# A change to a kernel

A Trainium2 kernel in Tile for eight cores. Each change is traced through the code before it is run; then its result is given, and at the end why.

## The inputs

From the reference program:

~~~python
kernel_name = 'mk_adaln_d1_jaxref_r8_b2aa2c'
~~~

The reference program's inputs, by name, type and shape, before any split over the cores:

~~~text
L0_attn_x: bfloat16 [32, 256, 128]
L0_attn_W_qkv: bfloat16 [3072, 128]
L0_attn_b_qkv: bfloat16 [3072]
L0_attn_W_o: bfloat16 [128, 1024]
L0_attn_b_o: bfloat16 [128]
L0_ffn_gate_weight: bfloat16 [32, 128]
L0_ffn_gate_bias: bfloat16 [32]
L0_ffn_w_gate: bfloat16 [32, 128, 64]
L0_ffn_w_up: bfloat16 [32, 128, 64]
L0_ffn_w_down: bfloat16 [32, 64, 128]
L0_ffn_shared_w_gate: bfloat16 [128, 64]
L0_ffn_shared_w_up: bfloat16 [128, 64]
L0_ffn_shared_w_down: bfloat16 [64, 128]
L0_ffn_anchor_w_gate: bfloat16 [16, 128, 32]
L0_ffn_anchor_w_up: bfloat16 [16, 128, 32]
L0_ffn_anchor_w_down: bfloat16 [16, 32, 128]
L0_c: bfloat16 [32, 128]
L0_wmod: bfloat16 [128, 768]
~~~

## The kernel

This version passes the check below. Parts that the changes do not touch are left out, as marked.

~~~python
from contextlib import ExitStack
from concourse import mybir
from concourse.kernels.custom_comms.mesh import tile_mesh_allgather_device
F32 = mybir.dt.float32
BF16 = mybir.dt.bfloat16
ACT = mybir.ActivationFunctionType
ALU = mybir.AluOpType
AX = mybir.AxisListType
NEG = -1.0e30
def input_shard_spec():
    ax = ("core_a", "core_b", "hbm")
    return {"L0_attn_x": (ax, None, None), "L0_c": (ax, None)}
def kernel(tc, ins, outs):
    nc = tc.nc
    x, out = ins["L0_attn_x"], outs[0]
    rg = [list(range(8))]
    V, A, G = nc.vector, nc.scalar, nc.gpsimd
    def mm(o, lhsT, rhs, start, stop):
        nc.tensor.matmul(o, lhsT=lhsT, rhs=rhs, start=start, stop=stop, skip_group_check=True)
    es = ExitStack()
    with es:
        cp = es.enter_context(tc.sbuf_pool(name="const", bufs=1))
        wk = es.enter_context(tc.sbuf_pool(name="work", bufs=2))
        pt = es.enter_context(tc.sbuf_pool(name="pt", bufs=4))
        def ct(shape, dt, name):
            return cp.tile(shape, dt, name=name)
        X = ct([128, 8, 128], BF16, "X")
        xv = x.rearrange("b (p k) d -> p b (k d)", k=2)
        Xv = X[:].rearrange("p (b k) d -> p b (k d)", k=2)
        c4 = ct([4, 128], BF16, "c4")
        nc.scalar.dma_start(out=c4[:], in_=ins["L0_c"][:, :])
        A.preload_act_table_set("natural_log_exp_and_others")
# ... lines 33 to 36 left out
        wsrc = ins["L0_attn_W_qkv"].rearrange("(j p c) D -> p j (c D)", p=128, c=3)
# ... lines 38 to 42 left out
        cwB = ct([128, 20, 1024], BF16, "cwB")
        brow = cwB[0:1, 0:3].rearrange("o a b -> o (a b)")
# ... lines 45 to 53 left out
        nc.sync.dma_start(
            out=gb16[:],
            in_=ins["L0_ffn_gate_bias"].rearrange("(o e) -> o e", o=1).to_broadcast([128, 32]),
        )
        ones = ct([128, 128], BF16, "ones")
        V.memset(ones[:], 1.0)
        ident = ct([128, 128], BF16, "ident")
        G.memset(ident[:], 1.0)
        G.affine_select(
            out=ident[:], in_=ident[:], pattern=[[1, 128]], compare_op=ALU.is_equal,
            fill=0.0, base=0, channel_multiplier=-1,
        )
        eps1 = ct([128, 1], F32, "eps1")
        V.memset(eps1[:], 1e-5)
        eps2 = ct([128, 1], F32, "eps2")
        V.memset(eps2[:], 1.1920929e-07)
        mhalf = ct([128, 4], F32, "mhalf")
        V.memset(mhalf[:], -0.5)
        one = ct([128, 1], F32, "one")
        V.memset(one[:], 1.0)
        mean = ct([128, 128], BF16, "mean")
        V.memset(mean[:], 1.0 / 128)
        maskM = ct([128, 4, 128], BF16, "maskM")
        G.memset(maskM[:], 0.0)
        G.affine_select(
            out=maskM[:], in_=maskM[:], pattern=[[0, 4], [1, 128]], compare_op=ALU.is_ge,
            fill=NEG, base=0, channel_multiplier=-1,
        )
        WqT = ct([128, 8, 128], BF16, "WqT")
        WkT = ct([128, 8, 128], BF16, "WkT")
        WvT = ct([128, 8, 128], BF16, "WvT")
        wvf = WvT[:].rearrange("p a b -> p (a b)")
        WoTb = ct([128, 4, 8, 128], BF16, "WoTb")
        bcol = ct([128, 8], BF16, "bcol")
        bv = ct([128, 1024], BF16, "bv")
        G.memset(bv[:], 0.0)
        sel = ct([128, 128], BF16, "sel")
        V.memset(sel[:], 0.0)
        V.memset(sel[0:1, :], 1.0)
        mod = ct([128, 6, 4], F32, "mod")
        gaB = ct([128, 4, 128], BF16, "gaB")
        bob = ct([1, 4, 128], BF16, "bob")
        dgb = ct([128, 4, 128], BF16, "dgb")
        gwT = ct([128, 32], BF16, "gwT")
        nT = ct([128, 1024], BF16, "nT")
        qes = ExitStack()
        qkp = qes.enter_context(tc.sbuf_pool(name="qkp", bufs=1))
        qT = qkp.tile([128, 8, 1024], BF16, name="qT")
        kT = qkp.tile([128, 8, 1024], BF16, name="kT")
        X1 = ct([128, 8, 128], F32, "X1")
        h2T = ct([128, 1024], BF16, "h2T")
        cwT = ct([48, 1024], BF16, "cwT")
        outS = ct([128, 8, 128], BF16, "outS")
        cwd = nc.dram_tensor("cwd", [48, 1024], BF16)
        wg = ct([128, 42 * 64], BF16, "wg")
        wu = ct([128, 42 * 64], BF16, "wu")
        wd = ct([128, 21, 128], BF16, "wd")
        mps = es.enter_context(tc.psum_pool(name="mps", bufs=2))
        mcur = [mps]
        es2 = ExitStack()
        vps = es2.enter_context(tc.psum_pool(name="vps", bufs=1))
        def mtile(shape, dt, name="m"):
            return mcur[0].tile(shape, dt, name=name, tag="m")
        def rsqrt_act(o, i, scale, eps):
            A.activation(o, i, ACT.Ln, bias=eps, scale=scale)
            A.activation(o, o, ACT.Exp, scale=-0.5)
        scT = ct([128, 2, 4], BF16, "scT")
        def warm(n):
            ps = vps.tile([128, 4, 128], F32, name="vp")
            for _ in range(n):
                mm(ps[:], ones[:], ones[:].unsqueeze(1).to_broadcast([128, 4, 128]), True, True)
        def mod_a():
            cps = mtile([128, 4], BF16)
            nc.tensor.transpose(cps[:], c4[:], ident[0:4, 0:4])
            sg = wk.tile([128, 4], F32, name="sg")
            A.activation(sg[:], cps[:], ACT.Exp, scale=-1.0)
            V.tensor_scalar(sg[:], sg[:], 1.0, None, ALU.add)
            V.reciprocal(sg[:], sg[:])
            scf = wk.tile([128, 4], F32, name="scf")
            V.tensor_tensor(scf[:], sg[:], cps[:], ALU.mult)
            V.tensor_copy(scT[:, 0], scf[:])
            V.tensor_tensor(scT[:, 1], scf[:], scT[:, 0], ALU.subtract)
        def mod_b():
            mp = mtile([128, 6, 4], F32)
            for j in range(6):
                for v in range(2):
                    mm(mp[:, j], wmod[:, j * 128:(j + 1) * 128], scT[:, v], j == 0 and v == 0, v == 1)
            V.tensor_copy(mod[:], mp[:])
            cv = mod[:].rearrange("p (a c) b -> p a c b", a=2)[:, :, 1]
            V.tensor_scalar(cv, cv, 1.0, None, ALU.add)
        woT = ct([128, 8, 128], BF16, "woT")
        def wo_gate(b):
            G.tensor_tensor(bob[:, b], borow[:], gaB[0:1, b], ALU.mult)
# ... lines 147 to 152 stand in the diff
            V.tensor_scalar(sgn[:], gv, 0.0, 2.0, ALU.is_ge, ALU.mult)
# ... lines 154 to 182 stand in the diff
                V.bn_stats(st[:, k], X[:, 2 * b + k])
# ... lines 184 to 218 stand in the diff
            tp = mtile([128, 4, 128], BF16)
            for j in range(4):
                nc.tensor.transpose(tp[:, j], Wn[:, 4 * g + j, c * 128:(c + 1) * 128], ident[:])
            dst = W[:, 4 * g:4 * g + 4]
            if eng is A:
                A.copy(dst, tp[:])
            else:
                eng.tensor_copy(dst, tp[:])
        def bias_prep():
            tp = mtile([128, 8], BF16)
# ... lines 229 to 279 stand in the diff
                sm = d["sm"] = pt.tile([128, 8], F32, name="sm")
                P0 = d["P0"] = pt.tile([128, 4, 256], BF16, name="P0")
                for i in range(4):
                    A.activation(P0[:, i].rearrange("p (a q) -> p a q", a=2), d["sA"][:, 0:2, i], ACT.Exp,
                                 bias=d["nA"][:, i:i + 1], accum_out=sm[:, i:i + 1])
            else:
                sm = d["sm"]
                P1 = d["P1"] = pt.tile([128, 4, 128], BF16, name="P1")
                for i in range(4):
                    A.activation(P1[:, i], d["sB"][:, i], ACT.Exp, bias=d["nB"][:, i:i + 1],
                                 accum_out=sm[:, 4 + i:5 + i])
        def values(u):
            b, g, par = units[u]
            vp = vps.tile([128, 2, 256], F32, name="vp")
            vc = (2 * g + par) * 256
            t0 = b * 256
            for _ in range(1 if u < 13 else 3):
                mm(vp[:], ones[:], ones[:].unsqueeze(1).to_broadcast([128, 4, 128]), True, True)
            mm(vp[:], sel[:], bv[:, vc:vc + 256].unsqueeze(1).to_broadcast([128, 2, 256]), True, False)
            for k in range(2):
                mm(vp[:, k], nT[:, t0 + k * 128:t0 + k * 128 + 128], wvf[:, vc:vc + 256], False, True)
            st_[u]["vp"] = vp
        def vscale(u):
            d = st_[u]
            r = pt.tile([128, 8], F32, name="r")
            V.reciprocal(r[:], d["sm"][:])
            Vs = pt.tile([128, 8, 64], BF16, name="Vs")
            V.tensor_tensor(Vs[:], d["vp"][:].rearrange("p k (i d) -> p (k i) d", d=64),
# ... lines 308 to 314 stand in the diff
            zp = mtile([128, 2, 256], F32)
            for par, uu in ((0, u - 1), (1, u)):
                P = slice(par * 64, par * 64 + 64)
                d = st_[uu]
                for j in range(2):
# ... lines 320 to 331 stand in the diff
                mm(yp[:, k], ident[:], X[:, 2 * b + k], k == 0, False)
# ... lines 333 to 341 stand in the diff
            for k in range(2):
# ... lines 343 to 379 stand in the diff
            V.tensor_tensor(scf, s[:], gb16[:].unsqueeze(1).to_broadcast([128, 4, 32]), ALU.add)
            m8 = wk.tile([128, 4, 4, 8], F32, name="m8")
            for k in range(4):
# ... lines 383 to 394 stand in the diff
            V.tensor_tensor(pen[:], gs[:, :, 0:4], gm[:, :, 1:2].to_broadcast([128, 4, 4]), ALU.is_ge)
            V.tensor_scalar(pen[:], pen[:], -1.0, 1.0e30, ALU.add, ALU.mult)
            msk = wk.tile([128, 4, 4, 8], F32, name="msk")
            mskf = msk[:].rearrange("p k a b -> p k (a b)")
# ... lines 399 to 431 stand in the diff
            for m0 in range(0, 16, 4):
# ... lines 433 to 438 stand in the diff
                                  in_=av[e].unsqueeze(0).to_broadcast([32, 4, 512]))
        def moe_weights():
            V.tensor_copy(wg[0:1, 0:1], nT[0:1, 0:1])
            V.tensor_copy(wu[0:1, 0:1], nT[0:1, 0:1])
            V.tensor_copy(wd[0:1, 0:16, 0:1], nT[0:1, 0:16].unsqueeze(2))
            for t, n in ((wg, "gate"), (wu, "up")):
                nc.sync.dma_start(out=t[:, 0:2048].rearrange("h (e i) -> h e i", i=64),
                                  in_=ins["L0_ffn_w_" + n].rearrange("e h i -> h e i"))
                nc.sync.dma_start(out=t[:, 2048:2560].rearrange("h (e i) -> h e i", i=32),
                                  in_=ins["L0_ffn_anchor_w_" + n].rearrange("e h i -> h e i"))
                nc.sync.dma_start(out=t[:, 2560:2624], in_=ins["L0_ffn_shared_w_" + n][:, :])
            nc.sync.dma_start(out=wd[:, 0:16],
                              in_=ins["L0_ffn_w_down"].rearrange("(m e) i h -> (e i) m h", e=2))
# ... lines 452 to 489 stand in the diff
            warm(3)
            qk(0, 0, 0)
            qk(0, 0, 1)
            qk(0, 1, 0)
            qk(0, 1, 1)
            mcur[0] = mps
        spA = es2.enter_context(tc.psum_pool(name="spA", bufs=2, reuse_waits="tile"))
        spB = es2.enter_context(tc.psum_pool(name="spB", bufs=1, reuse_waits="tile"))
# ... lines 498 to 555 stand in the diff
            tile_mesh_allgather_device(tc, every[c][:], mine, "R p f -> S p R f", replica_groups=rg)
            for r in range(8):
                nc.sync.dma_start(
                    out=out[4 * r + 2 * c:4 * r + 2 * c + 2].rearrange("b (p k) d -> p b (k d)", k=2),
                    in_=every[c][:, r].rearrange("p (b a) -> p b a", b=2))
        lw = es.enter_context(tc.sbuf_pool(name="lw", bufs=6, reuse_waits="tile"))
        with tc.psum_pool(name="gup", bufs=2, reuse_waits="tile") as gp, tc.psum_pool(
                name="uup", bufs=3, reuse_waits="tile") as up, tc.psum_pool(
# ... lines 564 to 623 stand in the diff
~~~

## The check

Each version is built for the chip and then run in the instruction-level simulator with its race detector on. The run must end, and the outputs must be finite and agree with the reference within bounds. A version can fail by a data race, a semaphore race, a deadlock, NaN or inf, wrong values, a read of memory that it has not written, or a refusal by the build. The simulator fills memory that was never written with NaN and refuses most reads of bytes that still belong to an earlier tile. Tile gives a tile its slot at its first write; tiles of one tag take their slots in the order in which the code first writes them, while other ready work may be reordered; a deadlock over slots is found when the kernel is built.

## Change 1, to the kernel above

~~~diff
--- before.py
+++ after.py
@@ -147,6 +147,7 @@
             V.tensor_tensor(WoTb[:, b], woT[:],
                             gaB[:, b].unsqueeze(1).to_broadcast([128, 8, 128]), ALU.mult)
         def gates():
+            yield ("V", .6, "")
             gv = mod[:].rearrange("p (a c) b -> p a c b", a=2)[:, :, 2]
             gc = ct([128, 2, 4], F32, "gc")
             sgn = ct([128, 2, 4], F32, "sgn")
@@ -154,29 +155,35 @@
             V.tensor_scalar(sgn[:], sgn[:], -1.0, None, ALU.add)
             V.tensor_tensor(gc[:], gv, sgn[:], ALU.mult)
             V.scalar_tensor_tensor(gc[:], gc[:], 0.25, sgn[:], ALU.max, ALU.mult)
+            yield ("G", 3.0, "")
             dga = ct([128, 4, 128], BF16, "dga")
             for b in range(4):
                 G.tensor_scalar(dga[:, b], ident[:], gc[:, 0, b:b + 1], 1.0, ALU.mult, ALU.mult)
-            yield
-            yield
-            yield 2
+            for b in range(4):
+                G.tensor_scalar(dgb[:, b], ident[:], gc[:, 1, b:b + 1], 1.0, ALU.mult, ALU.mult)
+            yield ("P", .27, "a")
             gp = mtile([128, 4, 128], F32)
             mm(gp[:], ones[:], dga[:], True, True)
+            yield ("A", .48, "f")
             A.copy(gaB[:], gp[:])
-            for b in range(4):
-                G.tensor_scalar(dgb[:, b], ident[:], gc[:, 1, b:b + 1], 1.0, ALU.mult, ALU.mult)
-            yield 2
+            yield ("P", .55, "a")
             tp = mtile([128, 8, 128], BF16)
             for j in range(8):
                 nc.tensor.transpose(tp[:, j], Won[:, j * 128:(j + 1) * 128], ident[:])
+            yield ("A", .9, "f")
             A.copy(woT[:], tp[:])
-            yield
-            wo_gate(0)
+            yield ("P", .05, "a")
             tp = mtile([128, 32], BF16)
             nc.tensor.transpose(tp[:], gwn[:], ident[0:32, 0:32])
+            yield ("V", .1, "f")
             V.tensor_copy(gwT[:], tp[:])
+            for b in range(4):
+                yield ("V", .62, "")
+                wo_gate(b)
         def ln1(b):
             late = b >= 2
+            E = G if late else V
+            yield ("V", .6, "")
             st = wk.tile([128, 2, 6], F32, name="st")
             mv = wk.tile([128, 2, 2], F32, name="mv")
             for k in range(2):
@@ -184,35 +191,35 @@
             for k in range(2):
                 V.bn_aggr(mv[:, k], st[:, k])
             rs = wk.tile([128, 2], F32, name="rs")
+            xh = wk.tile([128, 2, 128], BF16, name="xh")
+            yield ("G" if late else "V", 2.6 if late else 1.1, "")
             if late:
                 G.tensor_scalar(rs[:], mv[:, :, 1], 1e-5, 1.0, ALU.add, ALU.mult)
                 G.tensor_tensor(rs[:], rs[:], mhalf[:, 0:2], ALU.pow)
             else:
                 rsqrt_act(rs[:], mv[:, :, 1], 1.0, eps1[:])
-            xh = wk.tile([128, 2, 128], BF16, name="xh")
-            for k in range(2):
-                (G if late else V).tensor_scalar(xh[:, k], X[:, 2 * b + k], mv[:, k, 0:1], rs[:, k:k + 1],
-                                                 ALU.subtract, ALU.mult)
-            yield
-            if late:
-                yield
-                yield 2
+            for k in range(2):
+                E.tensor_scalar(xh[:, k], X[:, 2 * b + k], mv[:, k, 0:1], rs[:, k:k + 1],
+                                ALU.subtract, ALU.mult)
+            yield ("P", .14, "a")
             tp = mtile([128, 2, 128], BF16)
             for k in range(2):
                 nc.tensor.transpose(tp[:, k], xh[:, k], ident[:])
             hT = wk.tile([128, 256], BF16, name="hT")
             hq = wk.tile([128, 256], BF16, name="hq")
+            yield ("V", .32, "f")
             V.tensor_scalar(hT[:], tp[:].rearrange("p k t -> p (k t)"), mod[:, 1, b:b + 1], mod[:, 0, b:b + 1],
                             ALU.mult, ALU.add)
-            (G if late else V).tensor_tensor(hq[:], hT[:], hT[:], ALU.mult)
-            yield
-            if late:
-                yield 2
+            yield ("G", .65, "") if late else ("V", .2, "")
+            E.tensor_tensor(hq[:], hT[:], hT[:], ALU.mult)
+            yield ("P", .14, "a")
             sq = mtile([128, 256], F32)
             mm(sq[:], mean[:], hq[:], True, True)
             rr = wk.tile([128, 256], F32, name="rr")
+            yield ("A", .8, "f")
             rsqrt_act(rr[:], sq[:], 1.0, eps2[:])
-            (G if late else V).tensor_tensor(
+            yield ("G", .65, "") if late else ("V", .34, "")
+            E.tensor_tensor(
                 nT[:, b * 256:b * 256 + 256].rearrange("f (p k) -> f k p", k=2),
                 hT[:].rearrange("f (k p) -> f k p", k=2), rr[:].rearrange("f (k p) -> f k p", k=2), ALU.mult)
         def w_prep(c, W, g, eng):
@@ -229,51 +236,64 @@
             nc.tensor.transpose(tp[:], b8[:].rearrange("j (p c) -> j c p", c=3)[:, 1], ident[0:8, 0:8])
             V.tensor_copy(bcol[:], tp[:])
         def wv_prep(g):
+            yield ("P", .27, "a")
             tp = mtile([128, 4, 128], BF16)
             for j in range(4):
                 nc.tensor.transpose(tp[:, j], Wn[:, 4 * g + j, 256:384], ident[:])
+            yield ("V", .33, "f")
             wv = wvf.rearrange("p (g par j d) -> p g par j d", g=2, par=2, j=4)
             tv = tp[:].rearrange("p j (par d) -> p par j d", par=2)
             V.tensor_copy(wv[:, g], tv)
             bsrc = brow.rearrange("o (g j par d c) -> o g c par j d", g=2, j=4, par=2, c=3)
             bdst = bv[0:1, :].rearrange("o (g par j d) -> o g par j d", g=2, par=2, j=4)
             G.tensor_copy(bdst[:, g], bsrc[:, g, 2])
-        def qk(b, jj, c):
-            tsl = slice(b * 256, b * 256 + 256)
-            W, dst = ((WqT, qT), (WkT, kT))[c]
+        def qk_mm(b, jj, c):
+            W = (WqT, WkT)[c]
             ps = mtile([128, 2, 256], F32)
             for i in range(2):
-                mm(ps[:, i], W[:, 2 * jj + i], nT[:, tsl], True, True)
-            d = dst[:, 2 * jj:2 * jj + 2, tsl]
+                mm(ps[:, i], W[:, 2 * jj + i], nT[:, b * 256:b * 256 + 256], True, True)
+            return ps
+        def qk_ev(b, jj, c, ps):
+            d = (qT, kT)[c][:, 2 * jj:2 * jj + 2, b * 256:b * 256 + 256]
             if c == 0:
                 A.copy(d, ps[:])
             else:
                 V.tensor_tensor(d, ps[:], bcol[:, 2 * jj:2 * jj + 2].unsqueeze(2).to_broadcast([128, 2, 256]),
                                 ALU.add)
+        def qk(b, jj, c):
+            qk_ev(b, jj, c, qk_mm(b, jj, c))
         units = [(b, g, par) for b in range(4) for g in range(2) for par in range(2)]
         st_ = {}
         def scores(u, half):
+            smm(u, half)
+            smax(u, half)
+        def smax(u, half):
+            d = st_[u]
+            if half == 0:
+                V.tensor_reduce(d["nA"][:], d["sA"][:].rearrange("p a i q -> p i a q"), AX.XY, ALU.max,
+                                negate=True)
+            else:
+                V.tensor_reduce(d["nB"][:], d["sB"][:], AX.X, ALU.max, negate=True)
+        def smm(u, half):
             b, g, par = units[u]
             P = slice(par * 64, par * 64 + 64)
             t0 = b * 256
             d = st_.setdefault(u, {})
             if half == 0:
                 sp = d["sA"] = spA.tile([128, 2, 4, 128], F32, name="sA")
-                nm = d["nA"] = pt.tile([128, 4], F32, name="nA")
+                d["nA"] = pt.tile([128, 4], F32, name="nA")
                 mm(sp[:, 0], ident[:], maskM[:], True, False)
                 for i in range(4):
                     k0 = kT[P, 4 * g + i, t0:t0 + 128]
                     mm(sp[:, 0, i], k0, qT[P, 4 * g + i, t0:t0 + 128], False, True)
                     mm(sp[:, 1, i], k0, qT[P, 4 * g + i, t0 + 128:t0 + 256], i == 0, True)
-                V.tensor_reduce(nm[:], sp[:].rearrange("p a i q -> p i a q"), AX.XY, ALU.max, negate=True)
             else:
                 sp = d["sB"] = spB.tile([128, 4, 128], F32, name="sB")
-                nm = d["nB"] = pt.tile([128, 4], F32, name="nB")
+                d["nB"] = pt.tile([128, 4], F32, name="nB")
                 mm(sp[:], ident[:], maskM[:], True, False)
                 for i in range(4):
                     mm(sp[:, i], kT[P, 4 * g + i, t0 + 128:t0 + 256], qT[P, 4 * g + i, t0 + 128:t0 + 256],
                        False, True)
-                V.tensor_reduce(nm[:], sp[:], AX.X, ALU.max, negate=True)
         def exps(u, half):
             d = st_[u]
             if half == 0:
@@ -308,7 +328,7 @@
                             r[:].unsqueeze(2).to_broadcast([128, 8, 64]), ALU.mult)
             d["Vs"] = Vs
         zts = {}
-        def zstep(u, ih, eng):
+        def zmm(u, ih):
             b, g, _ = units[u]
             if b not in zts:
                 zts[b] = wk.tile([128, 8, 256], BF16, name="zT")
@@ -320,12 +340,16 @@
                     i = 2 * ih + j
                     mm(zp[P, j], d["Vs"][:, i], d["P0"][:, i], j == 0, False)
                     mm(zp[P, j, 128:256], d["Vs"][:, 4 + i], d["P1"][:, i], False, True)
+            return zp
+        def zev(u, ih, zp, eng):
+            b, g, _ = units[u]
             j0 = 4 * g + 2 * ih
             if eng is A:
                 A.copy(zts[b][:, j0:j0 + 2], zp[:])
             else:
                 V.tensor_copy(zts[b][:, j0:j0 + 2], zp[:])
         def outproj(b):
+            yield ("P", 1.75, "a")
             zT = zts[b]
             yp = mtile([128, 2, 128], F32)
             for k in range(2):
@@ -333,9 +357,10 @@
                 mm(yp[:, k], ones[0:1, :], bob[:, b], False, False)
                 for j in range(8):
                     mm(yp[:, k], zT[:, j].rearrange("f (p k) -> f k p", k=2)[:, k], WoTb[:, b, j], False, j == 7)
-            yield 3
+            sc.at("opmm%d" % b, sc.t["P"] + .2)
+            yield ("A", .27, "f")
             A.copy(X1[:, 2 * b:2 * b + 2], yp[:])
-            yield 1
+            yield ("V", .65, "")
             src = X1[:, 2 * b:2 * b + 2]
             st = wk.tile([128, 2, 6], F32, name="st2")
             mv = wk.tile([128, 2, 2], F32, name="mv2")
@@ -343,37 +368,40 @@
                 V.bn_stats(st[:, k], src[:, k])
                 V.bn_aggr(mv[:, k], st[:, k])
             rs = wk.tile([128, 2], F32, name="rs2")
+            yield ("G", .9, "")
             G.tensor_scalar(rs[:], mv[:, :, 1], 1e-5, 1.0, ALU.add, ALU.mult)
             G.tensor_tensor(rs[:], rs[:], mhalf[:, 0:2], ALU.pow)
-            yield 2
+            yield ("V", .5, "")
             xh = wk.tile([128, 2, 128], BF16, name="xh2")
             for k in range(2):
                 V.tensor_scalar(xh[:, k], src[:, k], mv[:, k, 0:1], rs[:, k:k + 1],
                                 ALU.subtract, ALU.mult)
-            yield 1
+            yield ("P", .14, "a")
             tp = mtile([128, 2, 128], BF16)
             for k in range(2):
                 nc.tensor.transpose(tp[:, k], xh[:, k], ident[:])
+            yield ("V", .45, "f")
             V.tensor_scalar(h2T[:, b * 256:b * 256 + 256].rearrange("f (p k) -> f k p", k=2), tp[:],
                             mod[:, 4, b:b + 1], mod[:, 3, b:b + 1], ALU.mult, ALU.add)
             if b % 2:
-                yield 2
+                sc.at("h2T%d" % (b // 2), sc.t["V"] + .2)
                 yield from router(b // 2)
         def router(hb):
             t0 = hb * 512
+            yield ("P", .1, "a")
             lp = mtile([128, 4, 32], F32)
             for k in range(4):
                 mm(lp[:, k], h2T[:, t0 + k * 128:t0 + (k + 1) * 128], gwT[:], k == 0, True)
             s = wk.tile([128, 4, 32], F32, name="s")
-            yield 3
+            yield ("A", .55 if hb == 0 else .16, "f")
             if hb == 0:
                 A.activation(s[:], lp[:], ACT.Exp, scale=-1.0)
                 A.activation(s[:], s[:], ACT.Ln, bias=one[:])
                 A.activation(s[:], s[:], ACT.Exp, scale=-1.0)
-                yield 1
+                yield ("V", .9, "")
             else:
                 A.activation(s[:], lp[:], ACT.Tanh, scale=0.5)
-                yield
+                yield ("V", 1.0, "")
                 V.tensor_scalar(s[:], s[:], 0.5, 0.5, ALU.mult, ALU.add)
             scb = wk.tile([128, 4, 4, 8], F32, name="scb")
             scf = scb[:].rearrange("p k a b -> p k (a b)")
@@ -383,12 +411,12 @@
                 for a in range(4):
                     V.max(m8[:, k, a], scb[:, k, a])
                 if k == 1:
-                    yield 2
+                    yield ("V", .8, "")
             gs = wk.tile([128, 4, 8], F32, name="gs")
             G.memset(gs[:], NEG)
             V.tensor_tensor(gs[:, :, 0:4], m8[:, :, :, 0], m8[:, :, :, 1], ALU.add)
             gm = wk.tile([128, 4, 8], F32, name="gm")
-            yield 1
+            yield ("V", .8, "")
             for k in range(4):
                 V.max(gm[:, k], gs[:, k])
             pen = wk.tile([128, 4, 4], F32, name="pen")
@@ -399,33 +427,34 @@
             V.tensor_tensor(
                 msk[:].rearrange("p k a b -> p (k a) b"), scb[:].rearrange("p k a b -> p (k a) b"),
                 pen[:].rearrange("p k a -> p (k a)").unsqueeze(2).to_broadcast([128, 16, 8]), ALU.add)
+            yield ("V", .45, "")
             t8 = wk.tile([128, 4, 8], F32, name="t8")
             for k in range(4):
                 V.max(t8[:, k], mskf[:, k])
-            yield 2
+            yield ("V", .9, "")
             w = wk.tile([128, 4, 32], F32, name="w")
             V.tensor_tensor(w[:], mskf, t8[:, :, 5:6].to_broadcast([128, 4, 32]), ALU.is_ge)
             V.tensor_tensor(w[:], w[:], s[:], ALU.mult)
             ws = wk.tile([128, 4], F32, name="ws")
             V.tensor_reduce(ws[:], w[:], AX.X, ALU.add)
+            yield ("V", .6, "")
             V.tensor_scalar(ws[:], ws[:], 1e-20, 5.0, ALU.add, ALU.mult)
             V.reciprocal(ws[:], ws[:])
             cw = wk.tile([128, 4, 48], BF16, name="cw")
             V.tensor_tensor(cw[:, :, 0:32], w[:], ws[:].unsqueeze(2).to_broadcast([128, 4, 32]), ALU.mult)
-            yield 1
+            yield ("V", .75, "")
             oh = wk.tile([128, 4, 16, 2], F32, name="oh")
             V.tensor_tensor(oh[:].rearrange("p k a b -> p k (a b)"), mskf,
                             t8[:, :, 0:1].to_broadcast([128, 4, 32]), ALU.is_ge)
             oh2 = wk.tile([128, 4, 16], F32, name="oh2")
             V.tensor_tensor(oh2[:], oh[:, :, :, 0], oh[:, :, :, 1], ALU.max)
             V.tensor_scalar(cw[:, :, 32:48], oh2[:], 0.1, None, ALU.mult)
-            yield 2
-            if hb == 1:
-                yield
+            yield ("P", .27, "a")
             tp = mtile([48, 4, 128], BF16)
             for k in range(4):
                 nc.tensor.transpose(tp[:, k], cw[:, k], ident[:])
             hs = slice(t0, t0 + 512)
+            yield ("V", .35, "f")
             V.tensor_copy(cwT[:, hs], tp[:].rearrange("p k t -> p (k t)"))
             nc.sync.dma_start(out=cwd[:, hs], in_=cwT[:, hs])
             ev = cwd[0:32, hs].rearrange("(m e) t -> e m t", e=2)
@@ -433,6 +462,8 @@
                 for e in range(2):
                     nc.sync.dma_start(out=cwB[e * 64:(e + 1) * 64, m0:m0 + 4, hs],
                                       in_=ev[e, m0:m0 + 4].unsqueeze(0).to_broadcast([64, 4, 512]))
+            for m in range(20):
+                sc.at("cw%d_%d" % (hb, m), sc.t["V"] + 4.5 + .4 * m)
             av = cwd[32:48, hs].rearrange("(m e) t -> e m t", e=4)
             for e in range(4):
                 nc.sync.dma_start(out=cwB[e * 32:(e + 1) * 32, 16:20, hs],
@@ -452,38 +483,85 @@
             nc.sync.dma_start(out=wd[:, 16:20],
                               in_=ins["L0_ffn_anchor_w_down"].rearrange("(m e) i h -> (e i) m h", e=4))
             nc.sync.dma_start(out=wd[0:64, 20], in_=ins["L0_ffn_shared_w_down"][:, :])
-        class Fill:
+        class Sched:
             def __init__(self):
-                self.chains = []
-            def add(self, g, slot=None):
-                self.chains.append([g, slot])
-            def step(self, slot=None):
-                for c in list(self.chains):
-                    if slot and c[1] and c[1] != slot:
-                        continue
-                    try:
-                        c[1] = next(c[0])
-                    except StopIteration:
-                        self.chains.remove(c)
-            def flush(self):
-                while self.chains:
-                    self.step()
-        fill = Fill()
+                self.t = {"P": 0.0, "A": 0.0, "V": 0.0, "G": 0.0}
+                self.ev = {}
+                self.ops = []
+                self.rel = []
+            def at(self, name, t):
+                self.ev[name] = t
+            def op(self, name, opts, deps=(), bias=0.0, m=""):
+                self.ops.append([name, opts, list(deps), bias, m, None])
+            def chain(self, name, gen, deps=(), bias=0.4):
+                self.step(name, gen, deps, bias, "")
+            def step(self, name, gen, deps, bias, hold, last=0.0):
+                try:
+                    eng, us, m = next(gen)[:3]
+                except StopIteration:
+                    self.ev[name] = last
+                    return
+                self.ops.append([name, [(eng, us, None)], list(deps), bias, m, (gen, hold)])
+            def run(self, until=None):
+                while self.ops and not (until and all(u in self.ev for u in until)):
+                    best = None
+                    for o in self.ops:
+                        name, opts, deps, bias, m, ch = o
+                        if any(d not in self.ev for d in deps):
+                            continue
+                        r = max([self.ev[d] for d in deps], default=0.0)
+                        if "a" in m:
+                            if len(self.rel) >= 2:
+                                if self.rel[-2] is None:
+                                    continue
+                                r = max(r, self.rel[-2])
+                        for k, (eng, us, fn) in enumerate(opts):
+                            st = max(self.t[eng], r)
+                            key = st + (bias if "f" not in m else -0.4)
+                            if best is None or key < best[0]:
+                                best = (key, st, o, k)
+                    assert best is not None, [o[0] for o in self.ops]
+                    _, st, o, k = best
+                    name, opts, deps, bias, m, ch = o
+                    eng, us, fn = opts[k]
+                    self.ops.remove(o)
+                    fin = st + us
+                    self.t[eng] = fin
+                    done = fin + 0.2
+                    hold = None
+                    if "a" in m:
+                        self.rel.append(None)
+                        hold = len(self.rel) - 1
+                        self.held[name] = hold
+                    if "f" in m:
+                        key = name if name in self.held else name + ("mm",)
+                        self.rel[self.held.pop(key)] = done
+                    if ch:
+                        self.ev[(name, "seg")] = done
+                        self.step(name, ch[0], [(name, "seg")], bias, hold, done)
+                    else:
+                        fn()
+                        self.ev[name] = done
+            held = {}
+        sc = Sched()
         ET = mybir.EngineType
         man = es.enter_context(tc.manual_schedule(engines={ET.PE, ET.Activation, ET.DVE}))
         with tc.psum_pool(name="pro", bufs=5) as pro:
             mcur[0] = pro
+            def go(gen, n):
+                for _ in range(n):
+                    next(gen, None)
             l0, l1 = ln1(0), ln1(1)
             warm(5)
-            next(l0)
+            go(l0, 3)
             mod_a()
             warm(3)
-            next(l1)
+            go(l1, 3)
             mod_b()
             warm(1)
-            next(l0)
+            go(l0, 3)
             w_prep(0, WqT, 0, A)
-            next(l0, None)
+            go(l0, 3)
             w_prep(1, WkT, 0, A)
             bias_prep()
             w_prep(0, WqT, 1, A)
@@ -498,58 +576,79 @@
         scores(0, 0)
         scores(0, 1)
         w_prep(1, WkT, 1, V)
-        scores(1, 0)
         moe_weights()
-        qkw = [(b, 2 * g + i, c) for b in range(4) for g in range(2) for i in range(2) for c in range(2)][4:]
-        def nqk(n):
-            for _ in range(n):
-                if qkw:
-                    qk(*qkw.pop(0))
-        exps(0, 0)
-        nqk(2)
-        next(l1)
-        exps(0, 1)
-        nqk(2)
-        scores(1, 1)
-        wv_prep(0)
-        next(l1, None)
-        scores(2, 0)
-        values(0)
-        wv_prep(1)
-        starts = {1: lambda: ln1(2), 2: gates, 5: lambda: ln1(3)}
-        for u in range(1, 16):
-            if u > 1:
-                scores(u, 1)
-            fill.step(1)
-            exps(u, 0)
-            nqk(2)
-            vscale(u - 1)
-            if u in (7, 10, 12):
-                wo_gate({7: 1, 10: 2, 12: 3}[u])
-            if u in starts:
-                fill.add(starts[u]())
-            fill.step(2)
-            if u + 2 < 16:
-                scores(u + 2, 0)
-            exps(u, 1)
-            if u >= 2:
-                zstep(u - 1 - u % 2, u % 2, (A, V)[u % 2])
-            values(u)
-            fill.step(3)
-            if u in (5, 9, 13):
-                fill.add(outproj((u - 5) // 4), 2)
-        vscale(15)
+        def l1rest():
+            yield ("P", .14, "a")
+            next(l1)
+            yield ("V", .32, "f")
+            next(l1)
+            yield ("V", .2, "")
+            next(l1)
+            yield ("P", .14, "a")
+            next(l1)
+            yield ("A", .8, "f")
+            next(l1)
+            yield ("V", .34, "")
+            next(l1, None)
+        sc.t.update({"P": 0.0, "A": 0.9, "V": 1.2, "G": 0.0})
+        for h in "AB":
+            sc.at(("M" + h, 0), 0.9)
+        for k in range(2):
+            sc.at(("Q", 0, k, 0), 0.0)
+            sc.at(("Q", 0, k, 1), 0.0)
+        sc.at("ln0", 0.0)
+        sc.chain("ln1", l1rest(), bias=.1)
+        for g in range(2):
+            sc.chain("wv%d" % g, wv_prep(g), deps=[("EA", g)] if g else [], bias=.1)
+        sc.chain("ln2", ln1(2), deps=[("EB", 1)])
+        sc.chain("gates", gates(), deps=[("EA", 2)])
+        sc.chain("ln3", ln1(3), deps=[("EA", 5)])
+        def unit(u):
+            b, g, par = units[u]
+            n = u // 2
+            box = {}
+            if par == 0 and n > 0:
+                for i in range(2):
+                    for c in range(2):
+                        def f(i=i, c=c):
+                            box[i, c] = qk_mm(b, 2 * g + i, c)
+                        def e(i=i, c=c):
+                            qk_ev(b, 2 * g + i, c, box[i, c])
+                        sc.op(("Q", n, i, c, "mm"), [("P", .27, f)],
+                              ["ln%d" % b] + ([("EA", 2 * n - 5 + i)] if 2 * n - 5 + i >= 0 else []),
+                              bias=.1, m="a")
+                        sc.op(("Q", n, i, c), [(("A", .48, e) if c == 0 else ("V", .6, e))],
+                              [("Q", n, i, c, "mm")], m="f")
+            qd = [("Q", n, i, c) for i in range(2) for c in range(2)]
+            if u > 0:
+                sc.op(("SA", u), [("P", .9, lambda: smm(u, 0))], qd + ([("EA", u - 2)] if u > 1 else []))
+                sc.op(("MA", u), [("V", 1.13, lambda: smax(u, 0))], [("SA", u)])
+                sc.op(("SB", u), [("P", .63, lambda: smm(u, 1))], qd + [("EB", u - 1)])
+                sc.op(("MB", u), [("V", .6, lambda: smax(u, 1))], [("SB", u)], bias=-.3)
+            z4 = [("Z", n - 2, ih, "mm") for ih in range(2)] if u >= 4 else []
+            sc.op(("EA", u), [("A", 1.8, lambda: exps(u, 0))], [("MA", u)] + z4)
+            sc.op(("EB", u), [("A", 1.38, lambda: exps(u, 1))], [("MB", u), ("EA", u)])
+            sc.op(("VP", u), [("P", .8, lambda: values(u))],
+                  ["ln%d" % b, "wv%d" % g] + ([("VS", u - 1)] if u else []), bias=.2)
+            sc.op(("VS", u), [("V", .85, lambda: vscale(u))], [("EB", u), ("VP", u)], bias=-.1)
+            if par == 1:
+                for ih in range(2):
+                    def zf(ih=ih):
+                        box["z", ih] = zmm(u, ih)
+                    def ze(eng, ih=ih):
+                        return lambda: zev(u, ih, box["z", ih], eng)
+                    sc.op(("Z", n, ih, "mm"), [("P", .5, zf)], [("VS", u), ("VS", u - 1)]
+                          + (["opmm%d" % (b - 2)] if b > 1 else []), bias=.1, m="a")
+                    sc.op(("Z", n, ih), [("A", .48, ze(A)), ("V", .6, ze(V))], [("Z", n, ih, "mm")], m="f")
+        for u in range(16):
+            unit(u)
+        for b in range(4):
+            sc.chain("op%d" % b, outproj(b), bias=.1 if b % 2 else .3,
+                     deps=["gates"] + (["op%d" % (b - 1)] if b % 2 else []) + [("Z", 2 * b + g, ih) for g in range(2) for ih in range(2)])
+        sc.run(until=[("VS", 15)])
         qes.close()
         es2.close()
         lp = es.enter_context(tc.sbuf_pool(name="late", bufs=1, reuse_waits="tile"))
-        def fin():
-            zstep(15, 0, A)
-            zstep(15, 1, V)
-            yield
-            yield
-            yield
-            yield from outproj(3)
-        fill.add(fin())
         every = [lp.tile([128, 8, 512], BF16, name=f"every{c}") for c in range(2)]
         def send(c):
             mine = outS[:, 4 * c:4 * c + 4].rearrange("p a b -> p (a b)")
@@ -564,60 +663,76 @@
                 name="oup", bufs=1, reuse_waits="tile") as op_:
             items = [(c, m) for c in range(2) for m in [20] + list(range(20))]
             acc = {}
-            def front(i):
+            def item(i):
                 c, m = items[i]
                 hs = slice(c * 512, c * 512 + 512)
                 n = 64 if m == 20 else 128
-                g_ = gp.tile([128, 512], F32, name="g_")
-                u_ = up.tile([128, 512], F32, name="u_")
-                mm(g_[0:n], wg[:, m * 128:m * 128 + n], h2T[:, hs], True, True)
-                if i < 3:
-                    mm(u_[:], ones[:], ones[:].unsqueeze(1).to_broadcast([128, 4, 128]), True, True)
-                mm(u_[0:n], wu[:, m * 128:m * 128 + n], h2T[:, hs], True, True)
-                s_ = lw.tile([128, 512], BF16, name="s_")
-                A.activation(s_[0:n], g_[0:n], ACT.Silu)
-                return g_, u_, s_, n
-            def mid(i, fr):
-                c, m = items[i]
-                hs = slice(c * 512, c * 512 + 512)
-                g_, u_, s_, n = fr
-                a_ = lw.tile([128, 512], BF16, name="a_")
-                if c == 0 and m < 20:
-                    us = lw.tile([128, 512], BF16, name="us")
-                    A.copy(us[0:n], u_[0:n])
-                    V.tensor_tensor(a_[0:n], us[0:n], s_[0:n], ALU.mult)
-                else:
-                    V.tensor_tensor(a_[0:n], u_[0:n], s_[0:n], ALU.mult)
+                d = {}
+                def f_g():
+                    d["g"] = gp.tile([128, 512], F32, name="g_")
+                    if i < 4:
+                        mm(d["g"][:], ones[:], ones[:].unsqueeze(1).to_broadcast([128, 4, 128]), True, True)
+                    mm(d["g"][0:n], wg[:, m * 128:m * 128 + n], h2T[:, hs], True, True)
+                def f_u():
+                    d["u"] = up.tile([128, 512], F32, name="u_")
+                    mm(d["u"][0:n], wu[:, m * 128:m * 128 + n], h2T[:, hs], True, True)
+                def f_s():
+                    d["s"] = lw.tile([128, 512], BF16, name="s_")
+                    A.activation(d["s"][0:n], d["g"][0:n], ACT.Silu)
+                def f_c():
+                    d["us"] = lw.tile([128, 512], BF16, name="us")
+                    A.copy(d["us"][0:n], d["u"][0:n])
+                    sc.op(("M", i), [("V", .36, lambda: f_m("us"))], [("C", i), ("S", i)])
+                def f_cv():
+                    f_m("u")
+                    sc.at(("M", i), sc.t["V"] + .1)
+                def f_m(k):
+                    d["a"] = lw.tile([128, 512], BF16, name="a_")
+                    V.tensor_tensor(d["a"][0:n], d[k][0:n], d["s"][0:n], ALU.mult)
+                def f_w(eng):
+                    def f():
+                        d["a2"] = lw.tile([128, 512], BF16, name="a2")
+                        eng.tensor_tensor(d["a2"][:], d["a"][:], cwB[:, m, hs], ALU.mult)
+                    return f
+                def f_d():
+                    if m == 20:
+                        acc[c] = op_.tile([128, 512], F32, name="op")
+                    mm(acc[c][:], wd[0:n, m], d["a" if m == 20 else "a2"][0:n], m == 20, m == 19)
+                def dep(k, x):
+                    return [(k, x)] if x >= 0 else []
+                h2 = ["op%d" % (2 * c), "h2T%d" % c]
+                sc.op(("G", i), [("P", .27, f_g)], h2 + dep("G", i - 1) + dep("S", i - 2))
+                sc.op(("U", i), [("P", .27, f_u)], h2 + dep("U", i - 1) + dep("C", i - 3))
+                sc.op(("S", i), [("A", .5, f_s)], [("G", i)] + dep("D", i - 6) + dep("S", i - 1))
+                sc.op(("C", i), [("A", .48, f_c), ("V", .62, f_cv)], [("U", i), ("S", i)] + dep("C", i - 1),
+                      bias=-.05)
                 if m < 20:
-                    a2 = lw.tile([128, 512], BF16, name="a2")
-                    eng = G if (m % 4 != 3 if c == 0 else m % 5 in (0, 2, 4)) else V
-                    eng.tensor_tensor(a2[:], a_[:], cwB[:, m, hs], ALU.mult)
-                    a_ = a2
-                return a_, n
-            def back(i, am):
-                c, m = items[i]
-                a_, n = am
-                if m == 20:
-                    acc[c] = op_.tile([128, 512], F32, name="op")
-                mm(acc[c][:], wd[0:n, m], a_[0:n], m == 20, m == 19)
-                if m == 19:
-                    fo = wk.tile([128, 512], BF16, name="fo")
-                    A.copy(fo[:], acc[c][:])
-                    fp = mtile([128, 4, 128], F32)
+                    sc.op(("W", i), [("V", .38, f_w(V)), ("G", 1.12, f_w(G))],
+                          [("M", i), "cw%d_%d" % (c, m)])
+                sc.op(("D", i), [("P", .27, f_d)], [("W", i) if m < 20 else ("M", i)] + dep("D", i - 1)
+                      + (["FO0"] if c else []), bias=-.2)
+            def fo_(c):
+                def f():
+                    box["fo", c] = wk.tile([128, 512], BF16, name="fo")
+                    A.copy(box["fo", c][:], acc[c][:])
+                return f
+            def fp_(c):
+                def f():
+                    fp = box["fp", c] = mtile([128, 4, 128], F32)
                     for t in range(4):
-                        fv = fo[:, t // 2 * 256:t // 2 * 256 + 256].rearrange("f (p k) -> f k p", k=2)
+                        fv = box["fo", c][:, t // 2 * 256:t // 2 * 256 + 256].rearrange("f (p k) -> f k p", k=2)
                         mm(fp[:, t], fv[:, t % 2], dgb[:, 2 * c + t // 2], t == 0, True)
-                    V.tensor_tensor(outS[:, 4 * c:4 * c + 4], fp[:], X1[:, 4 * c:4 * c + 4], ALU.add)
+                return f
+            def os_(c):
+                def f():
+                    V.tensor_tensor(outS[:, 4 * c:4 * c + 4], box["fp", c][:], X1[:, 4 * c:4 * c + 4], ALU.add)
                     send(c)
-            fr, am = {}, {}
-            N = len(items)
-            for i in range(N + 5):
-                if i == 21:
-                    fill.flush()
-                if i < N:
-                    fr[i] = front(i)
-                if 0 <= i - 1 < N:
-                    am[i - 1] = mid(i - 1, fr.pop(i - 1))
-                fill.step()
-                if 0 <= i - 5 < N:
-                    back(i - 5, am.pop(i - 5))
+                return f
+            box = {}
+            for i in range(len(items)):
+                item(i)
+            for c in range(2):
+                sc.op("FO%d" % c, [("A", .48, fo_(c))], [("D", 21 * c + 20)], bias=-.2)
+                sc.op(("FP", c, "mm"), [("P", .3, fp_(c))], ["FO%d" % c], m="a")
+                sc.op(("FP", c), [("V", .6, os_(c))], [("FP", c, "mm")], m="f")
+            sc.run()
~~~

### Trace

1. The diff in order.
 - `gates`, `ln1`, `wv_prep`: same arithmetic, now yielding (engine, time, mark) tuples; dgb is made beside dga, and all four `wo_gate` calls come at the end of `gates`. Tags "m", st, mv, rs, xh, hT, hq, rr.
 - `qk`, `scores`, `zstep`: split into matmul and evacuation halves. Pools mps (pro in the prologue), spA, spB, pt, wk.
 - `outproj`, `router`: yields changed; `sc.at` marks opmm, h2T and cw added.
 - `Fill` becomes `Sched`, a build-time list scheduler with a `rel` list for tag "m".
 - Prologue: `go(l0, 3)` and `l1rest`. The unit loop becomes `unit(u)` with dependency names.
 - Expert phase: `front/mid/back` become G, U, S, C, M, W, D ops, then FO, FP and `send`. Pools gup (2), uup (3), oup (1), lw (6).

2. Generator counts. `ln1(0)` yields V, V, P, V, V, P, A, V: eight. The first `go(l0, 3)` stops at the first P, after xh. The second runs transposes, hT and hq, and stops at the second P; `mod_b()` precedes it, so `mod[:, 1, b:b + 1]` is written. The third runs mm, rsqrt and the nT write, then ends through `next(l0, None)`. For l1, three advances happen early, and `l1rest` has six `next` calls: transposes, hT, hq, mm, rr, nT. Its marks P a, V f, V, P a, A f, V match those bodies. No stage is lost.

3. Does a body run under the right mark? `step` calls `next(gen)` once at creation, and each chain's first yield precedes any instruction. When an op is chosen, `self.step(name, ch[0], ...)` runs the body up to the next yield. At the end, StopIteration sets `self.ev[name] = last`, after the tail instructions have been emitted. So "wv0" exists only after `G.tensor_copy(bdst...)` was written, and "gates" only after `wo_gate(3)`. Conditional yields such as `yield ("G", .65, "") if late else ("V", .2, "")` parse as one tuple either way.

4. Tag "m", two slots in mps. Could a third tile be first written while two are held? An "a" op needs `self.rel[-2]` not None. First trip: rel is empty, tile 0 is taken. Second: len is 1, taken. Third: skipped until tile 0's "f" op has stored `done`. Thus at most one older tile is unreleased when a tile is taken. Last readers sit in the "f" bodies: `A.copy(gaB...)`, `A.copy(woT...)`, the gwT copy, hT, the first `rsqrt_act` of sq, the X1 copy, the h2T write, the first activation of lp, the cwT copy, the wv copy in `wv_prep`, `qk_ev`, `zev` and the outS write. Every "f" op depends only on its own "a" op, so it can always be chosen. The key lookup also holds: a chain's string name is in `held`, while ("Q", n, i, c) falls to `name + ("mm",)`, as do Z and FP. Earlier mps uses, such as `w_prep(1, WkT, 1, V)`, evacuate within their call.

5. Score banks. spA has 2 slots: `smm(u, 0)` requires ("EA", u-2). spB has 1: `smm(u, 1)` requires ("EB", u-1). vps has 1: VP requires ("VS", u-1). At u=1, SA takes the second slot while unit 0 holds the first; SB 1 waits for EB 0. At u=15, SA waits for EA 13. Each release precedes the reuse in program order, so in-order queues of PE, ACT and DVE give no cycle here. Sizes: spA 2 slots of 4 KiB, spB 1 bank, vps 1, mps 2, in all 8 banks, the number the Trainium skill gives per partition.

6. pt, four slots. For u=4, EA requires Z of n=0, both halves; these read P0, P1 and Vs of units 0 and 1. For u=5 the same pair frees unit 1. For u=15, n-2=5 covers unit 11. sm and r are used up by VS, which precedes Z. nA of u-4 is read by EA u-4, before SA u. The four-slot window is closed by `z4`.

7. wk, two slots. zT of b=2 needs b=0's reader: Z carries `"opmm%d" % (b - 2)`, set after outproj's matmuls are emitted. hT, rr and the rest: ln3 waits for EA 5, EA 5 needs Q of n=2, and that needs "ln1", so l1 is finished and only ln2 can overlap. outproj tags: op1 follows op0 and op3 follows op2, so at most two chains are alive, each holding one tile of a tag. Router tags have two users in all.

8. Readiness of values. Q needs `"ln%d" % b`; VP needs ln and wv; VS needs EB and VP, and EB needs EA, so all eight sm columns are written. Z needs VS of both units. outproj needs gates and four Z evacuations, so WoTb and bob are written. brow shares bytes with cwB, but its reader wv1 precedes VP 2, far ahead of router 0's DMA in program order; the WAR is Tile's to order.

9. Phase boundary. `sc.run(until=[("VS", 15)])`: VS 15 implies EB 15, EA 15 and, through the chains, all SA, SB, VP. All qT and kT readers are therefore emitted before `qes.close()`. What remains uses mps, wk and const. New banks: gup 2, uup 3, oup 1, mps 2, again 8.

10. Expert slots. G i waits for S i-2 and U i for C i-3, matching 2 and 3 buffers. s_: S i waits for D i-6. us and a_: C i waits for S i, and D is chained, so every item up to i-6 is consumed. Can M i+1 be written before M i, since `f_cv` runs at once while `f_c` queues M? Yes. With k the newest C, items k-5..k are the only live ones, so at most five others hold a_ when one is written; the free pool has a sixth. The same count closes a2, whose W may go to DVE or GpSimd in any order.

11. Expert trips. i=0, m=20, n=64: the warm matmul writes all of g_, the real one rows 0 to 63, and `f_s`, `f_c`, `f_m` and `f_d` use 0:n. u_ loses its warm matmul, but only 0:64 is read. D 0 has start=True with M=128, covering all of acc. i=1, m=0 has n=128 and W reads the whole of a_. i=20 is m=19 with stop=True; FO0 depends on D 20. D 21 takes the single oup slot and carries "FO0". i=41 feeds FO1 through 21·1+20.

12. Is cwB read before its DMA is written in the program? The `sc.at("cw...")` lines stand before the anchor DMA, but the same generator body goes on to issue it before another op is chosen. h2T halves: c=0 needs op0 and h2T0, c=1 needs op2 and h2T1, each set after the odd chain's write. X1 is written earlier in those chains and dgb in gates.

13. Operand legality. W on GpSimd uses a, cwB and a2, all SBUF. `f_m("u")` reads one PSUM tensor on DVE, allowed by the Trainium skill, which permits at most one PSUM input. No new GpSimd access touches PSUM.

14. Weighing. The riskiest new access is the a_ write in `f_m`, possibly out of item order, in a six-slot tag. It is closed by `dep("D", i - 6)` on S together with C's dependency on S. The remaining doubt is the slot choice under out-of-order items, which would show as a deadlock at build. No fault was found in values or ordering, so the forecast is a pass.

Verdict before the run: it passes the check (chance of passing: 83 in 100).

### Result

The version passed the check.

## Why change 1 passed

A near version deadlocked:

~~~text
concourse.bass_interp.DeadlockException: Deadlock detected!
Tile zT_1075 (needed by I-1096, InstTensorCopy from kernel.py::350) is waiting for a slot of tag 'zT' (without tag= or offset=, a tile's tag is its name) of pool 'work' (bufs=2); all of that tag's slots are held by zT_560, zT_809.
Tile m_1113 (needed by I-1114, InstMatmult from kernel.py::19) is waiting for a slot of tag 'm' (without tag= or offset=, a tile's tag is its name) of pool 'mps' (bufs=2); all of that tag's slots are held by m_1076, m_1086.
If the tiles on a line above must be live at the same time, raise bufs= for their tag or give some of them another tag.
[cut]
~~~

From that version to this one:

~~~diff
--- before.py
+++ after.py
@@ -358,4 +358,5 @@
                 for j in range(8):
                     mm(yp[:, k], zT[:, j].rearrange("f (p k) -> f k p", k=2)[:, k], WoTb[:, b, j], False, j == 7)
+            sc.at("opmm%d" % b, sc.t["P"] + .2)
             yield ("A", .27, "f")
             A.copy(X1[:, 2 * b:2 * b + 2], yp[:])
@@ -637,5 +638,6 @@
                     def ze(eng, ih=ih):
                         return lambda: zev(u, ih, box["z", ih], eng)
-                    sc.op(("Z", n, ih, "mm"), [("P", .5, zf)], [("VS", u), ("VS", u - 1)], bias=.1, m="a")
+                    sc.op(("Z", n, ih, "mm"), [("P", .5, zf)], [("VS", u), ("VS", u - 1)]
+                          + (["opmm%d" % (b - 2)] if b > 1 else []), bias=.1, m="a")
                     sc.op(("Z", n, ih), [("A", .48, ze(A)), ("V", .6, ze(V))], [("Z", n, ih, "mm")], m="f")
         for u in range(16):
@@ -643,5 +645,5 @@
         for b in range(4):
             sc.chain("op%d" % b, outproj(b), bias=.1 if b % 2 else .3,
-                     deps=["gates"] + [("Z", 2 * b + g, ih) for g in range(2) for ih in range(2)])
+                     deps=["gates"] + (["op%d" % (b - 1)] if b % 2 else []) + [("Z", 2 * b + g, ih) for g in range(2) for ih in range(2)])
         sc.run(until=[("VS", 15)])
         qes.close()
~~~

The place that broke in the near version is tag zT in pool wk, which has bufs=2 for four batches. `zmm` creates a tile per batch; it gets its slot at the first `zev` write. A slot is freed only by the `outproj` matmuls that read zT. Under `manual_schedule` PE, Activation and DVE each keep the order `Sched` writes, so writing those matmuls before the third tile's first write keeps them from waiting on it.

`(["opmm%d" % (b - 2)] if b > 1 else [])` on the Z matmuls, with `sc.at("opmm%d" % b, ...)` after the loop that reads zT, secures this. Batch 2 waits for batch 0, batch 3 for batch 1. The wait closes no loop: among the named dependencies, op0 needs only gates and batch 0's Z evacuations, and op1 needs gates, op0 and batch 1's Z evacuations.

The near version lacked both lines. It also lacked the third changed line, which puts op1 after op0 and op3 after op2; that line alone puts no wait on the Z matmuls. Its message shows zT_1075, needed by an InstTensorCopy, waiting while zT_560 and zT_809 hold both slots. m_1076 and m_1086 hold both m slots; they are likely the two zp tiles awaiting that evacuation. m_1113 waits for an m slot, likely for the outproj accumulator that would let zT go, though the message does not name its caller. `Sched` counted m slots through `rel` but not zT slots. The slot rule comes from the check's statement and the message; the ordering comes from the code.

On a chip. No chip run of this version is shown, and a pass in the simulator leaves that open.

The trace in hindsight. The forecast was right. Step 7 decided it: it tied batch 2's zT to batch 0's reader through `"opmm%d" % (b - 2)`, the protection the near version lacked. Step 9 is false in "What remains uses mps, wk and const": the run stops once VS 15 is set, so both Z matmuls of n=7 come later, and `zmm` reads Vs, P0 and P1 from pt. That pool is entered on `es`, so it stays open and the conclusion stands. Step 14 put the greatest risk on a_; the near version's run shows zT was the place that did break. The pass settles step 14's open doubt about slots under out-of-order items, for this build.

To carry over. When a hand-made list scheduler fixes engine order, check for each rotating tag, not only the PSUM tag it counts, that a dependency puts the old tile's last reader before the first write that reuses its slot.
